# Depthwise convolution of the last two chunk pairs: new tap schedules, with part of the final pair's taps done as diagonal matmuls on TensorE

A Trainium2 kernel in raw Bass, reviewed for correctness before it was run.

## The reference

~~~python
import numpy as np
import jax
import jax.numpy as jnp
def _softmax(x, axis=-1):
    return jax.nn.softmax(x, axis=axis)
def _gelu(x):
    return jax.nn.gelu(x, approximate=True)
def _silu(x):
    return jax.nn.silu(x)
def _sigmoid(x):
    return jax.nn.sigmoid(x)
def _layernorm(x, axis=-1, eps=1e-05):
    m = jnp.mean(x, axis=axis, keepdims=True)
    v = jnp.var(x, axis=axis, keepdims=True)
    return (x - m) / jnp.sqrt(v + eps)
def _scatter_add(tgt, idx, src, axis=0):
    return tgt.at[idx].add(src)
def _segment_sum(src, seg, n):
    return jax.ops.segment_sum(src, seg, n)
kernel_name = 'mk_cond_resid_d4_seqx_r4_3834bb'
def setup_inputs(seed: int=0):
    np.random.seed(seed)
    _w = jnp.asarray
    def _rec_inputs():
        import jax
        import jax.numpy as jnp
        _rk = jax.random.key(seed)
        x = -0.000125 + 0.9999 * jax.random.normal(jax.random.fold_in(_rk, 1), (32, 256, 256), jnp.float32)
        _lenS = 256 - jax.random.randint(jax.random.fold_in(_rk, 7), (32,), 0, max(1, 256 // 4) + 1, jnp.int32)
        _lenS2 = 256 - jax.random.randint(jax.random.fold_in(_rk, 8), (32,), 0, max(1, 256 // 4) + 1, jnp.int32)
        cond_1024 = -0.00493535 + 1.00056 * jax.random.normal(jax.random.fold_in(_rk, 11), (32, 256), jnp.float32)
        return (x, cond_1024)
    x, cond_1024 = _rec_inputs()
    def _L0_cond_setup():
        import jax, jax.numpy as jnp
        import numpy as np
        key = jax.random.key(seed)
        k1, k2, k3, k4 = jax.random.split(key, 4)
        B, T, I, H = (64, 128, 256, 256)
        X = jax.random.normal(k1, (B, T, I), dtype=jnp.float32)
        hs = jax.random.normal(k2, (B, H), dtype=jnp.float32)
        Wx = jax.random.normal(k3, (H, I), dtype=jnp.float32) * 0.02
        Wh = jax.random.normal(k4, (H, H), dtype=jnp.float32) * 0.02
        return {'X': X, 'hs': hs, 'Wx': Wx, 'Wh': Wh}
    _L0_cond_all = _L0_cond_setup()
    _L0_cond_in = {k: v for k, v in _L0_cond_all.items() if k in ('Wx', 'Wh')}
    del _L0_cond_all
    def _L1_cond_setup():
        import jax, jax.numpy as jnp
        import numpy as np
        from jax import lax
        ALPHA_LO = float(np.exp(-1.0 / 5.0))
        ALPHA_HI = float(np.exp(-1.0 / 25.0))
        THRESHOLD = 1.0
        @jax.custom_vjp
        def spike_boxcar(x):
            return (x > 0).astype(x.dtype)
        def _spike_fwd(x):
            return (spike_boxcar(x), x)
        def _spike_bwd(x, g):
            mask = ((x > -0.5) & (x <= 0.5)).astype(g.dtype)
            return (g * mask,)
        spike_boxcar.defvjp(_spike_fwd, _spike_bwd)
        key = jax.random.key(seed)
        kx, kW, kV, ka, ku, ks = jax.random.split(key, 6)
        B, T, I, H = (64, 250, 256, 256)
        x = jax.random.normal(kx, (B, T, I), dtype=jnp.float32)
        W = jax.random.normal(kW, (H, I), dtype=jnp.float32) / np.sqrt(I)
        V = jnp.linalg.qr(jax.random.normal(kV, (H, H), dtype=jnp.float32))[0]
        alpha = jax.random.uniform(ka, (H,), dtype=jnp.float32, minval=ALPHA_LO, maxval=ALPHA_HI)
        ut0 = jax.random.uniform(ku, (B, H), dtype=jnp.float32)
        st0 = jax.random.uniform(ks, (B, H), dtype=jnp.float32)
        return {'x': x, 'W': W, 'V': V, 'alpha': alpha, 'ut0': ut0, 'st0': st0}
    _L1_cond_all = _L1_cond_setup()
    _L1_cond_in = {k: v for k, v in _L1_cond_all.items() if k in ('W', 'V', 'alpha')}
    del _L1_cond_all
    def _L2_cond_setup():
        import jax, jax.numpy as jnp
        import numpy as np
        D_MODEL = 256
        D_FF = 1024
        N_EXPERTS = 8
        TOP_K = 2
        N_SHARED = 2
        B, T = (4, 512)
        key = jax.random.key(seed)
        ks = jax.random.split(key, 9)
        Hs = D_FF // 2
        Hr = D_FF // 4
        inp = {'x': jax.random.normal(ks[0], (B, T, D_MODEL), dtype=jnp.float32), 't_emb': jax.random.normal(ks[1], (B, D_MODEL), dtype=jnp.float32), 'W_router': 0.01 * jax.random.normal(ks[2], (N_EXPERTS, 2 * D_MODEL), dtype=jnp.float32), 'router_bias': jnp.zeros((N_EXPERTS,), dtype=jnp.float32), 's_w1': 0.02 * jax.random.normal(ks[3], (N_SHARED, Hs, D_MODEL), dtype=jnp.float32), 's_w3': 0.02 * jax.random.normal(ks[4], (N_SHARED, Hs, D_MODEL), dtype=jnp.float32), 's_w2': 0.02 * jax.random.normal(ks[5], (N_SHARED, D_MODEL, Hs), dtype=jnp.float32), 'r_w1': 0.02 * jax.random.normal(ks[6], (N_EXPERTS, Hr, D_MODEL), dtype=jnp.float32), 'r_w2': 0.02 * jax.random.normal(ks[7], (N_EXPERTS, D_MODEL, Hr), dtype=jnp.float32)}
        return inp
    _L2_cond_all = _L2_cond_setup()
    _L2_cond_in = {k: v for k, v in _L2_cond_all.items() if k in ('W_router', 'router_bias', 's_w1', 's_w3', 's_w2', 'r_w1', 'r_w2')}
    del _L2_cond_all
    def _L3_cond_setup():
        import jax, jax.numpy as jnp
        import numpy as np
        key = jax.random.key(seed)
        ks = jax.random.split(key, 8)
        B, L, D, N, K = (4, 1024, 256, 64, 4)
        return {'x': jax.random.normal(ks[0], (B, L, D), dtype=jnp.float32), 'conv_w': jax.random.normal(ks[1], (K, 1, D), dtype=jnp.float32) * 0.1, 'conv_b': jnp.zeros((D,), dtype=jnp.float32), 'Wp': jax.random.normal(ks[2], (D, 2 * N), dtype=jnp.float32) * (1.0 / np.sqrt(D)), 'bp': jnp.zeros((2 * N,), dtype=jnp.float32), 'Ws': jax.random.normal(ks[3], (D, N), dtype=jnp.float32) * (1.0 / np.sqrt(D)), 'bs': jnp.zeros((N,), dtype=jnp.float32), 'A_log': jax.random.normal(ks[4], (N,), dtype=jnp.float32) * 0.02, 'dt_log': jax.random.normal(ks[5], (N,), dtype=jnp.float32) * 0.02, 'Wo': jax.random.normal(ks[6], (N, D), dtype=jnp.float32) * (1.0 / np.sqrt(N)), 'bo': jnp.zeros((D,), dtype=jnp.float32)}
    _L3_cond_all = _L3_cond_setup()
    _L3_cond_in = {k: v for k, v in _L3_cond_all.items() if k in ('conv_b', 'Wp', 'bp', 'Ws', 'bs', 'A_log', 'dt_log', 'Wo', 'bo')}
    del _L3_cond_all
    return {'x': x, 'cond_1024': cond_1024, 'L0_cond_Wx': _L0_cond_in['Wx'], 'L0_cond_Wh': _L0_cond_in['Wh'], 'L1_cond_W': _L1_cond_in['W'], 'L1_cond_V': _L1_cond_in['V'], 'L1_cond_alpha': _L1_cond_in['alpha'], 'L2_cond_W_router': _L2_cond_in['W_router'], 'L2_cond_router_bias': _L2_cond_in['router_bias'], 'L2_cond_s_w1': _L2_cond_in['s_w1'], 'L2_cond_s_w3': _L2_cond_in['s_w3'], 'L2_cond_s_w2': _L2_cond_in['s_w2'], 'L2_cond_r_w1': _L2_cond_in['r_w1'], 'L2_cond_r_w2': _L2_cond_in['r_w2'], 'L3_cond_conv_b': _L3_cond_in['conv_b'], 'L3_cond_Wp': _L3_cond_in['Wp'], 'L3_cond_bp': _L3_cond_in['bp'], 'L3_cond_Ws': _L3_cond_in['Ws'], 'L3_cond_bs': _L3_cond_in['bs'], 'L3_cond_A_log': _L3_cond_in['A_log'], 'L3_cond_dt_log': _L3_cond_in['dt_log'], 'L3_cond_Wo': _L3_cond_in['Wo'], 'L3_cond_bo': _L3_cond_in['bo']}
def reference(x, cond_1024, L0_cond_Wx, L0_cond_Wh, L1_cond_W, L1_cond_V, L1_cond_alpha, L2_cond_W_router, L2_cond_router_bias, L2_cond_s_w1, L2_cond_s_w3, L2_cond_s_w2, L2_cond_r_w1, L2_cond_r_w2, L3_cond_conv_b, L3_cond_Wp, L3_cond_bp, L3_cond_Ws, L3_cond_bs, L3_cond_A_log, L3_cond_dt_log, L3_cond_Wo, L3_cond_bo):
    import jax
    import jax.numpy as jnp
    def _L0_cond_ref(X, hs, Wx, Wh):
        import jax, jax.numpy as jnp
        import numpy as np
        def step(h, x_t):
            h_next = jnp.tanh(x_t @ Wx.T + h @ Wh.T)
            return (h_next, h)
        _, hs_seq = jax.lax.scan(step, hs, jnp.swapaxes(X, 0, 1))
        return jnp.swapaxes(hs_seq, 0, 1)
    def _L1_cond_ref(x, W, V, alpha, ut0, st0):
        import jax, jax.numpy as jnp
        import numpy as np
        from jax import lax
        ALPHA_LO = float(np.exp(-1.0 / 5.0))
        ALPHA_HI = float(np.exp(-1.0 / 25.0))
        THRESHOLD = 1.0
        @jax.custom_vjp
        def spike_boxcar(x):
            return (x > 0).astype(x.dtype)
        def _spike_fwd(x):
            return (spike_boxcar(x), x)
        def _spike_bwd(x, g):
            mask = ((x > -0.5) & (x <= 0.5)).astype(g.dtype)
            return (g * mask,)
        spike_boxcar.defvjp(_spike_fwd, _spike_bwd)
        Wx = jnp.einsum('bti,hi->bth', x, W)
        a = jnp.clip(alpha, ALPHA_LO, ALPHA_HI)
        H = V.shape[0]
        Vz = V * (1.0 - jnp.eye(H, dtype=V.dtype))
        def step(carry, wx_t):
            ut, st = carry
            ut = a * (ut - st) + (1.0 - a) * (wx_t + st @ Vz)
            st = spike_boxcar(ut - THRESHOLD)
            return ((ut, st), st)
        Wx_t = jnp.swapaxes(Wx, 0, 1)
        _, s = lax.scan(step, (ut0, st0), Wx_t)
        return jnp.swapaxes(s, 0, 1)
    def _L2_cond_ref(x, t_emb, W_router, router_bias, s_w1, s_w3, s_w2, r_w1, r_w2):
        import jax, jax.numpy as jnp
        import numpy as np
        D_MODEL = 256
        D_FF = 1024
        N_EXPERTS = 8
        TOP_K = 2
        N_SHARED = 2
        B, T = (4, 512)
        Bn, Tn, C = x.shape
        N = Bn * Tn
        x_flat = x.reshape(N, C)
        t_flat = jnp.broadcast_to(t_emb[:, None, :], (Bn, Tn, C)).reshape(N, C)
        shared_out = jnp.zeros_like(x_flat)
        for e in range(N_SHARED):
            h = jax.nn.silu(x_flat @ s_w1[e].T) * (x_flat @ s_w3[e].T)
            shared_out = shared_out + h @ s_w2[e].T
        shared_out = shared_out / N_SHARED
        router_in = jnp.concatenate([x_flat, t_flat], axis=-1)
        s = jax.nn.sigmoid((router_in @ W_router.T).astype(jnp.float32))
        sel_scores = s + router_bias
        _, topk_idx = jax.lax.top_k(sel_scores, TOP_K)
        s_sel = jnp.take_along_axis(s, topk_idx, axis=1)
        denom = jnp.sum(s_sel, axis=1, keepdims=True)
        gates = jnp.where(denom > 1e-09, s_sel / (denom + 1e-09), 1.0 / TOP_K).astype(x.dtype)
        gates_full = jnp.sum(jax.nn.one_hot(topk_idx, N_EXPERTS, dtype=x.dtype) * gates[..., None], axis=1)
        routed_out = jnp.zeros_like(x_flat)
        for e in range(N_EXPERTS):
            h = jax.nn.gelu(x_flat @ r_w1[e].T, approximate=False)
            routed_out = routed_out + h @ r_w2[e].T * gates_full[:, e:e + 1]
        out = (shared_out + routed_out) / (N_SHARED + TOP_K)
        return out.reshape(Bn, Tn, C)
    def _L3_cond_ref(x, conv_w, conv_b, Wp, bp, Ws, bs, A_log, dt_log, Wo, bo):
        import jax, jax.numpy as jnp
        import numpy as np
        B, L, D = x.shape
        K = conv_w.shape[0]
        N = Ws.shape[1]
        x_pad = jnp.pad(x, ((0, 0), (K - 1, 0), (0, 0)))
        conv = conv_b + sum((x_pad[:, k:k + L, :] * conv_w[k, 0] for k in range(K)))
        proj = conv @ Wp + bp
        B_t = jax.nn.softplus(proj[..., :N])
        C_t = jnp.tanh(proj[..., N:])
        u = x @ Ws + bs
        A = -jax.nn.softplus(A_log)
        dt = jax.nn.softplus(dt_log)
        decay = 1.0 + dt * A
        def step(state, inputs):
            u_t, b_t, c_t = inputs
            state = decay * state + dt * b_t * u_t
            return (state, c_t * state)
        init = jnp.zeros((B, N), dtype=x.dtype)
        xs = tuple((jnp.swapaxes(a, 0, 1) for a in (u, B_t, C_t)))
        _, ys = jax.lax.scan(step, init, xs, unroll=4)
        y = jnp.swapaxes(ys, 0, 1)
        return y @ Wo + bo
    x = x + _L0_cond_ref(x, cond_1024, L0_cond_Wx, L0_cond_Wh)
    x = x + _L1_cond_ref(x, L1_cond_W, L1_cond_V, L1_cond_alpha, cond_1024, cond_1024)
    x = x + _L2_cond_ref(x, cond_1024, L2_cond_W_router, L2_cond_router_bias, L2_cond_s_w1, L2_cond_s_w3, L2_cond_s_w2, L2_cond_r_w1, L2_cond_r_w2)
    x = x + _L3_cond_ref(x, cond_1024[:, None, :], L3_cond_conv_b, L3_cond_Wp, L3_cond_bp, L3_cond_Ws, L3_cond_bs, L3_cond_A_log, L3_cond_dt_log, L3_cond_Wo, L3_cond_bo)
    return x
_drawn_inputs = setup_inputs
def setup_inputs(seed=0):
    import zlib
    import numpy as np
    out = dict(_drawn_inputs(seed))
    spreads = {'L2_cond_router_bias': (0.0, 0.334),
     'L3_cond_conv_b': (0.0, 0.1),
     'L3_cond_bp': (0.0, 0.288),
     'L3_cond_bs': (0.0, 0.1),
     'L3_cond_bo': (0.0, 0.554)}
    factors = {'L1_cond_V': 8.0,
     'L2_cond_W_router': 4.022,
     'L2_cond_s_w1': 5.747,
     'L2_cond_s_w3': 5.64,
     'L2_cond_s_w2': 5.716,
     'L2_cond_r_w1': 2.674,
     'L3_cond_A_log': 5.662,
     'L3_cond_dt_log': 4.039}
    for name, (base, spread) in spreads.items():
        noise = np.random.default_rng([zlib.crc32(name.encode()), seed]).standard_normal(out[name].shape)
        drawn = base * np.exp(spread * noise) if base else spread * noise
        out[name] = jnp.asarray(drawn.astype(out[name].dtype))
    for name, factor in factors.items():
        out[name] = (out[name] * factor).astype(out[name].dtype)
    return out
~~~

## The kernel before

This version passed the check below.

Parts that the change does not touch are left out, as marked.

~~~python
from contextlib import ExitStack
import concourse.bass as bass
from concourse import mybir
ALU = mybir.AluOpType
ACT = mybir.ActivationFunctionType
AX_X = mybir.AxisListType.X
F32 = mybir.dt.float32
F16 = mybir.dt.float16
U32 = mybir.dt.uint32
P = 128
B, T, D = 32, 256, 256
KD = D // P
N_SHARED, FF_SHARED = 2, 512
N_ROUTED, FF_ROUTED = 8, 256
N_STATE = 64
TAPS = B
STEPS = 8
TOK = STEPS * B
CHUNKS = T // STEPS
PAIRS = CHUNKS // 2
PAIR = 2 * TOK
HIST = (TAPS - 1) * B
QB = TOK // P
SHARED_UNITS = N_SHARED * FF_SHARED // (2 * P)
UNITS = SHARED_UNITS + N_ROUTED
BANKS = 4
LAG = 4
CHAIN_AT = 1
W_SCALE = 64.0
H_SCALE = 16.0
Y_SCALE = 1.0 / (W_SCALE * H_SCALE)
LAYER = 4.0
HIDS = 3
SPLITS = 6
GATE_OPS, CHOICE_OPS = 22, 12
HIST_TAPS = (HIST - PAIR) // B + 1
TAP_OPS = KD * TAPS
POST_OPS = 5
_SMALL = [
# ... lines 40 to 46 left out
SMALL = {}
# ... lines 48 to 51 left out
SMALL_COLS = _at
FIRST_COLS = SMALL["w"][0]
# ... lines 54 to 56 left out
BIG_COLS = RW2 + N_ROUTED * KD * FF_ROUTED
STAGE = 1024
STAGES = BIG_COLS // STAGE
STAGE_BUFS = 4
STAGE_SLOTS = [9, 12, 21, 22] + [2 * 12 + j for j in range(STAGES - 4)]
A_LO = 0.8187307530779818
A_HI = 0.9607894391523232
def last_user(m):
    use = lambda j: 2 * j + 1 if j < SHARED_UNITS else SHARED_UNITS + j
    before = use(m) - BANKS
    if before < 0:
        before += 2 * SHARED_UNITS + N_ROUTED
        return (before // 2 if before < 2 * SHARED_UNITS else before - SHARED_UNITS) - UNITS
    return before // 2 if before < 2 * SHARED_UNITS else before - SHARED_UNITS
_TAPS = [0, 0, 0, 0, 0, 5, 5, 2, 2, 3, 3, 3,
         7, 2, 2, 3, 1, 1, 1, 1, 1, 3, 2, 3,
         7, 2, 2, 3]
assert sum(_TAPS) == TAP_OPS and len(_TAPS) <= 2 * UNITS + LAG
def taps_at(slot):
    done = sum(_TAPS[:slot])
    return range(done, done + (_TAPS[slot] if slot < len(_TAPS) else 0))
class Turn:
    def __init__(self, i):
        self.i = i
    def chunk(self, offset):
        return self.i * 2 + offset
    def has(self, offset):
        return not isinstance(self.i, int) or 0 <= 2 * self.i + offset < CHUNKS
    def at(self, i):
        return isinstance(self.i, int) and self.i == i
    def has_pair(self, offset):
        return not isinstance(self.i, int) or 0 <= self.i + offset < PAIRS
X2_AT = 8
X1_AT = 9
CONV_AT = 4
POST_AT = (5, 6)
SCAN_AT = 5
OUT_AT = (7, 9)
SHIFT_AT = (4, 5, 6)
FIRST_TURN, LAST_TURN = 4, PAIRS - 1
TURNS = PAIRS + 3
def run_turns(engine, body, first=FIRST_TURN, last=LAST_TURN):
    for i in range(first):
        body(Turn(i))
    with engine.Fori(first, last + 1) as i:
        body(Turn(i))
    for i in range(last + 1, TURNS):
        body(Turn(i))
def slot_stage(t, hf, m):
    slot = (t.i * 2 + hf) * UNITS + m if isinstance(t.i, int) else -1
    return STAGE_SLOTS.index(slot) if slot in STAGE_SLOTS else -1
def wait(engine, sem, value):
    if not isinstance(value, int) or value > 0:
        engine.wait_ge(sem, value)
def build(nc: bass.Bass, x_t: bass.AP, small_w: bass.AP, big_w: bass.AP, out_t: bass.AP, gates_dram: bass.AP):
    with ExitStack() as ctx:
        def sb(name, shape, dt=F32):
            return ctx.enter_context(nc.sbuf_tensor(name, shape, dt))
        def psum(name, shape):
            return ctx.enter_context(nc.psum_tensor(name, shape, F32))
        def sem(name):
            return ctx.enter_context(nc.semaphore(name))
# ... lines 119 to 157 left out
        state_ln = sb("state_ln", [N_STATE, 2])
        state_sp = sb("state_sp", [N_STATE, 2])
        step_a = sb("step_a", [N_STATE, 1])
        decay = sb("decay", [N_STATE, 1])
        decay_run = sb("decay_run", [N_STATE, B, 2 * STEPS])
        w_out_dt = sb("w_out_dt", [N_STATE, D])
        x_in = [sb(f"x_in{p}", [P, KD, TOK]) for p in range(2)]
        h_rnn = [sb(f"h_rnn{p}", [P, KD, TOK]) for p in range(2)]
        x_split = [[sb(f"x_split{p}{j}", [P, KD, TOK], F16) for j in range(2)] for p in range(2)]
        h_split = [[sb(f"h_split{p}{j}", [P, KD, TOK], F16) for j in range(2)] for p in range(2)]
        x1_split = [[sb(f"x1_split{p}{j}", [P, KD, TOK], F16) for j in range(2)] for p in range(2)]
        x1 = [sb(f"x1_{p}", [P, KD, TOK]) for p in range(2)]
        u_mem = sb("u_mem", [P, KD, B])
        spikes = [sb(f"spikes{p}", [P, KD, TOK], F16) for p in range(2)]
        x2 = [sb(f"x2_{p}", [P, KD, TOK]) for p in range(2)]
        x2_split = [[sb(f"x2_split{p}{j}", [P, KD, TOK], F16) for j in range(2)] for p in range(2)]
        act_f = [sb(f"act_f{j}", [P, 2, TOK]) for j in range(2)]
        hid = [sb(f"hid{j}", [P, 2, TOK]) for j in range(HIDS)]
        hid_hi = [sb(f"hid_hi{j}", [P, 2, TOK], F16) for j in range(SPLITS)]
        hid_lo = [sb(f"hid_lo{j}", [P, 2, TOK], F16) for j in range(SPLITS)]
        gates = [sb(f"gates{p}", [P, QB, N_ROUTED]) for p in range(2)]
        gates_all = [sb(f"gates_all{p}", [P, TOK, N_ROUTED])[:] for p in range(2)]
        logits = sb("logits", [P, QB, N_ROUTED])
        half_scores = sb("half_scores", [P, QB, N_ROUTED])
        scores = sb("scores", [P, QB, N_ROUTED])
# ... lines 183 to 225 left out
        rnn_sums, h_ready, h_hi_done, h_lo_done = sem("rnn_sums"), sem("h_ready"), sem("h_hi_done"), sem("h_lo_done")
        x1_done, x1_hi_done, x1_lo_done = sem("x1_done"), sem("x1_hi_done"), sem("x1_lo_done")
        spike_sums, membrane, spiked = sem("spike_sums"), sem("membrane"), sem("spiked")
        x2_done, x2_hi_done, x2_lo_done = sem("x2_done"), sem("x2_hi_done"), sem("x2_lo_done")
        router_sums, gate_ops, scored = sem("router_sums"), sem("gate_ops"), sem("scored")
        gates_stored = sem("gates_stored")
        gates_loaded = [sem(f"gates_loaded{p}") for p in range(2)]
        hidden, activated = sem("hidden"), sem("activated")
        evacuated, gated = sem("evacuated"), sem("gated")
        hi_done, lo_done, summed = sem("hi_done"), sem("lo_done"), sem("summed")
        x3_done, hist_moved, hist_ready = sem("x3_done"), sem("hist_moved"), sem("hist_ready")
        taps_done, conv_copied = sem("taps_done"), sem("conv_copied")
        post_sums, post_copied, post_act = sem("post_sums"), sem("post_copied"), sem("post_act")
        post_ops, out_sums, out_done = sem("post_ops"), sem("out_sums"), sem("out_done")
        out_stored = sem("out_stored")
        cols = [slice(s * B, (s + 1) * B) for s in range(STEPS)]
        halves = [slice(q * TOK, (q + 1) * TOK) for q in range(2)]
        PREP_OPS = 17
        block = ctx.enter_context(nc.Block())
        @block.sync
        def _(sp):
            sp.dma_start(small[:, 0:FIRST_COLS], small_w[:, 0:FIRST_COLS]).then_inc(first_loaded, 16)
            for c in range(2):
                sp.dma_start(x_in[c][:], x_t[:, :, c * TOK:(c + 1) * TOK]).then_inc(x_loaded[c], 16)
            sp.dma_start(small[:, FIRST_COLS:], small_w[:, FIRST_COLS:]).then_inc(small_loaded, 16)
            for j in range(STAGE_BUFS):
                sp.dma_start(stage[j], big_w[:, j * STAGE:(j + 1) * STAGE]).then_inc(stage_loaded[j], 16)
            def turn(t):
                for hf in range(2):
                    if t.has(hf - 2):
# ... lines 256 to 258 left out
                        sp.wait_ge(gates_stored, 16 * (c + 1))
                        wait(sp, gated, N_ROUTED * (c - 1))
                        sp.dma_start(gates_all[hf], gates_dram[hf].rearrange("(o n) e -> o n e", o=1).broadcast_to((P, TOK, N_ROUTED))).then_inc(gates_loaded[hf], 16)
                    if t.has(hf) and t.has(hf + 2):
                        c = t.chunk(hf)
                        sp.wait_ge(x1_done, c + 1)
                        sp.dma_start(x_in[hf][:], x_t[:, :, bass.ds((c + 2) * TOK, TOK)]).then_inc(x_loaded[hf], 16)
                    if hf == 1 and t.has_pair(-3):
                        for q in range(2):
# ... lines 268 to 270 left out
            run_turns(sp, turn, last=LAST_TURN - 1)
            sp.wait_ge(out_stored, 16 * CHUNKS)
        @block.tensor
        def _(pe):
            PASSES = ((0, 0), (0, 1), (1, 0))
            def products(out, pairs, first=True):
                last = None
                for j, (w, v) in enumerate(pairs):
# ... lines 279 to 324 left out
            def turn(t):
                for hf in range(2):
                    for m in range(UNITS):
# ... lines 328 to 358 left out
                        if m == 0 and t.has(hf - 2):
                            c = t.chunk(hf - 2)
                            wait(pe, gate_ops, GATE_OPS * (c - 1) + 1)
                            if hf == 1 and t.has_pair(-3):
                                pe.wait_ge(post_copied, 3 * t.chunk(-4))
                            if hf == 0 and t.has_pair(-4):
                                pe.wait_ge(out_done, KD * t.chunk(-6))
                            for q in range(QB):
                                last = products(ps_misc[:, 0, q * N_ROUTED:(q + 1) * N_ROUTED],
                                                [(x2_split[hf][a][:, k, q * P:(q + 1) * P], router_split[b][:, k, :])
                                                 for k in range(KD) for a, b in PASSES], first=q == 0)
                            last.then_inc(router_sums, 1)
                        if m == 0 and t.has(hf):
                            c = t.chunk(hf)
                            pe.wait_ge(x_lo_done, c + 1)
                            wait(pe, h_ready, STEPS * c)
                            project(ps_rnn, every, wx_split, x_split[hf], every, first=True)
                        if m == 0 and t.has(hf - 1):
                            c = t.chunk(hf - 1)
                            if t.at(0):
                                pe.wait_ge(prep, PREP_OPS)
                            pe.wait_ge(x1_lo_done, c + 1)
                            wait(pe, spiked, STEPS * c)
                            project(ps_spike, every, w_spike_split, x1_split[1 - hf], every, first=True)
                        if hf == 0 and m in POST_AT and t.has_pair(-3):
                            j, q = t.i - 3, POST_AT.index(m)
                            pe.wait_ge(conv_copied, 2 * j + q + 1)
                            if q == 0:
                                pe.wait_ge(gate_ops, GATE_OPS * t.chunk(-2) + 1 if t.has(-2) else GATE_OPS * CHUNKS)
                                wait(pe, out_done, KD * 2 * j)
                            else:
                                pe.wait_ge(post_copied, 3 * (2 * j + 1))
                            products(ps_misc[:, 0, :], [(proj[:, k, :], convolved[:, k, halves[q]]) for k in range(KD)])
                            products(ps_misc[0:N_STATE, 1, :], [(skip[:, k, :], hist[:, k, HIST + q * TOK:HIST + (q + 1) * TOK]) for k in range(KD)], first=False).then_inc(post_sums, 1)
                        if hf == 1 and m in OUT_AT and t.has_pair(-3):
                            j, q = t.i - 3, OUT_AT.index(m)
                            if q == 0:
                                pe.wait_ge(post_copied, 3 * (2 * j + 2))
                                if t.has(-1):
                                    pe.wait_ge(gate_ops, GATE_OPS * t.chunk(-1) + 1)
                                pe.wait_ge(post_ops, POST_OPS * (j + 1))
                            else:
                                pe.wait_ge(out_done, KD * (2 * j + 1))
                            for mt in range(KD):
                                last = products(ps_misc[:, mt, :], [(w_out_dt[:, mt * P:(mt + 1) * P], y_t[:, halves[q]])], first=mt == 0)
                            last.then_inc(out_sums, 1)
            run_turns(pe, turn)
        @block.scalar
        def _(act):
            nc.scalar.preload_act_table_set("gelu_and_others")
            def state_logs():
                nc.scalar.preload_act_table_set("natural_log_exp_and_others")
                nc.scalar.activation(state_abs[:], logs[0:N_STATE, :], ACT.Abs).then_inc(prep_act, 1)
                act.wait_ge(prep_act, 1)
                nc.scalar.activation(state_exp[:], state_abs[:], ACT.Exp, scale=-1.0).then_inc(prep_act, 1)
                act.wait_ge(prep_act, 2)
                nc.scalar.activation(state_ln[:], state_exp[:], ACT.Ln, bias=1.0).then_inc(prep_act, 1)
# ... lines 416 to 420 left out
            def weight_stage(j):
                act.wait_ge(stage_loaded[j % STAGE_BUFS], 16 * (j // STAGE_BUFS + 1))
                nc.scalar.activation(w_hi[:, j * STAGE:(j + 1) * STAGE], stage[j % STAGE_BUFS], ACT.Copy, scale=W_SCALE).then_inc(stage_hi, 1)
            def turn(t):
                for hf in range(2):
                    for m in range(UNITS):
# ... lines 427 to 429 left out
                        if m == 0 and t.has(hf):
                            act.wait_ge(x_loaded[hf], 16 * (t.i + 1))
                            nc.scalar.activation(x_split[hf][0][:], x_in[hf][:], ACT.Copy).then_inc(x_hi_done, 1)
                        if 0 <= s < STEPS and t.has(hf):
                            c = t.chunk(hf)
                            act.wait_ge(rnn_sums, STEPS * c + s + 1)
                            to, at = (hf, cols[s + 1]) if s < STEPS - 1 else (1 - hf, cols[0])
                            nc.scalar.activation(h_split[to][0][:, :, at], ps_rnn[:, :, cols[s]], ACT.Tanh, scale=1.0 / W_SCALE).then_inc(h_hi_done, 1)
                            if s == STEPS - 1:
                                wait(act, x1_done, c)
                            nc.scalar.activation(h_rnn[to][:, :, at], ps_rnn[:, :, cols[s]], ACT.Tanh, scale=1.0 / W_SCALE).then_inc(h_ready, 1)
                        if m == X2_AT + 1 and t.has(hf - 1):
                            c = t.chunk(hf - 1)
                            act.wait_ge(x2_done, c + 1)
                            wait(act, hidden, UNITS * (c - 1))
                            nc.scalar.activation(x2_split[1 - hf][0][:], x2[1 - hf][:], ACT.Copy).then_inc(x2_hi_done, 1)
                        if m >= 1 and t.has(hf - 2) or m == 0 and t.has(hf - 3):
# ... lines 447 to 450 left out
                            else:
                                act.wait_ge(gated, N_ROUTED * c + n - SHARED_UNITS + 1)
                            wait(act, summed, UNITS * c + n - SPLITS + 1)
                            nc.scalar.activation(hid_hi[n % SPLITS][:], hid[n % HIDS][:], ACT.Copy).then_inc(hi_done, 1)
                        if hf == 0 and m - 1 in POST_AT and t.has_pair(-3):
                            j, q = t.i - 3, POST_AT.index(m - 1)
                            act.wait_ge(post_sums, 2 * j + q + 1)
                            if q == 0:
                                wait(act, post_ops, POST_OPS * j)
                            nc.scalar.activation(z_b[:, halves[q]], ps_misc[0:N_STATE, 0, :], ACT.Identity, bias=proj_bias[0:N_STATE, :]).then_inc(post_copied, 1)
                            nc.scalar.activation(c_t[:, halves[q]], ps_misc[N_STATE:P, 0, :], ACT.Tanh, bias=proj_bias[N_STATE:P, :]).then_inc(post_copied, 1)
                            nc.scalar.activation(u_t[:, halves[q]], ps_misc[0:N_STATE, 1, :], ACT.Identity, bias=skip_bias[0:N_STATE, :]).then_inc(post_copied, 1)
                        if hf == 1 and m == 0 and t.has_pair(-3):
                            j = t.i - 3
                            act.wait_ge(post_copied, 3 * (2 * j + 2))
                            nc.scalar.activation(z_soft[:], z_b[:], ACT.Abs).then_inc(post_act, 1)
                            nc.scalar.preload_act_table_set("natural_log_exp_and_others")
                            act.wait_ge(post_act, 3 * j + 1)
                            nc.scalar.activation(z_soft[:], z_soft[:], ACT.Exp, scale=-1.0).then_inc(post_act, 1)
                            act.wait_ge(post_act, 3 * j + 2)
                            nc.scalar.activation(z_soft[:], z_soft[:], ACT.Ln, bias=1.0).then_inc(post_act, 1)
                            if not t.has(hf - 2):
                                nc.scalar.preload_act_table_set("gelu_and_others")
                        if m == 0 and t.has(hf - 2):
                            nc.scalar.preload_act_table_set("silu_and_others")
                        if hf == 0 and m == CONV_AT and t.has_pair(-3):
                            j = t.i - 3
                            act.wait_ge(taps_done, TAP_OPS * (j + 1))
                            for q in range(2):
                                nc.scalar.activation(convolved[:, :, halves[q]], conv[:, :, halves[q]], ACT.Copy).then_inc(conv_copied, 1)
                        if m == SHARED_UNITS and t.has(hf - 2):
                            nc.scalar.preload_act_table_set("gelu_and_others")
                        if t.has(hf - 2):
                            c = t.chunk(hf - 2)
                            if m == 1:
                                act.wait_ge(gate_ops, GATE_OPS * c + 1)
                                nc.scalar.activation(half_scores[:], logits[:], ACT.Tanh, scale=0.5).then_inc(scored, 1)
                            act.wait_ge(hidden, UNITS * c + m + 1)
                            if m < SHARED_UNITS:
                                wait(act, evacuated, SHARED_UNITS * c + m - 1)
                                nc.scalar.activation(act_f[m % 2][:], ps_hid[(2 * m) % BANKS][:], ACT.Silu, scale=1.0 / W_SCALE).then_inc(activated, 1)
                            else:
                                act.wait_ge(lo_done, UNITS * c + m - HIDS + 1)
                                nc.scalar.activation(hid[m % HIDS][:], ps_hid[(SHARED_UNITS + m) % BANKS][:], ACT.Gelu, scale=1.0 / W_SCALE).then_inc(activated, 1)
                        n = slot_stage(t, hf, m)
                        if n >= 1 and n + STAGE_BUFS - 1 < STAGES:
# ... lines 497 to 499 left out
                        if hf == 0 and m in SHIFT_AT and t.has_pair(-2):
                            j, part_ = t.i - 2, SHIFT_AT.index(m)
                            mid = HIST // 2
                            if part_ == 0:
                                if t.at(2):
                                    act.wait_ge(hist_zeroed, 1)
                                wait(act, taps_done, TAP_OPS * j)
                                nc.scalar.activation(hist[:, :, 0:mid], hist[:, :, PAIR:PAIR + mid], ACT.Copy).then_inc(hist_moved, 1)
                            if part_ == 1:
                                act.wait_ge(hist_moved, 2 * j + 1)
                                wait(act, out_done, KD * 2 * (j - 1))
                                nc.scalar.activation(hist[:, :, mid:HIST], hist[:, :, PAIR + mid:PAIR + HIST], ACT.Copy).then_inc(hist_moved, 1)
                            if part_ == 2:
                                act.wait_ge(x3_done, 2 * (j + 1))
                                act.wait_ge(hist_moved, 2 * j + 2)
                                wait(act, post_sums, 2 * j)
                                nc.scalar.activation(hist[:, :, HIST:], x3_new[:], ACT.Copy).then_inc(hist_ready, 1)
                        if m == X1_AT + 1 and t.has(hf):
                            c = t.chunk(hf)
# ... lines 519 to 523 left out
        def _(dve):
# ... lines 525 to 529 left out
            n_rnn = [0]
            def split(halves_, source, scale, count):
                count(nc.vector.tensor_scalar(halves_[0][:], source, scale, None, ALU.mult))
                count(nc.vector.scalar_tensor_tensor(halves_[1][:], source, scale, halves_[0][:], ALU.mult, ALU.subtract))
# ... lines 534 to 537 left out
            dve.wait_ge(first_loaded, 16)
            nc.vector.tensor_copy(h_rnn[0][:, :, cols[0]], cond).then_inc(h_start, 1)
            split(cond_split, cond, 1.0, rnn_prepared)
            split(wx_split, wx, W_SCALE, rnn_prepared)
            split(wh_split, wh, W_SCALE, rnn_prepared)
            nc.vector.tensor_scalar(u_mem[:], cond, W_SCALE, None, ALU.mult).then_inc(rnn_weights, 1)
            dve.wait_ge(small_loaded, 16)
            prepared(nc.vector.tensor_scalar(a_col[:], alpha_col[:, :, 0], A_LO, A_HI, ALU.max, ALU.min))
# ... lines 546 to 559 left out
            prepared(nc.vector.tensor_copy(cond_logits[:], ps_misc[:, 0, 0:N_ROUTED]))
            assert n_prep[0] == PREP_OPS
            def last_layer_constants():
                dve.wait_ge(prep_act, 3)
                prepared(nc.vector.scalar_tensor_tensor(state_sp[:], logs[0:N_STATE, :], 0.0, state_ln[:], ALU.max, ALU.add))
                prepared(nc.vector.tensor_tensor(step_a[:], state_sp[:, 0:1], state_sp[:, 1:2], ALU.mult))
                prepared(nc.vector.tensor_scalar(decay[:], step_a[:], -1.0, 1.0, ALU.mult, ALU.add))
                prepared(nc.vector.memset(decay_run[:], 1.0))
                prepared(nc.vector.tensor_scalar(decay_run[:], decay_run[:], decay[:, 0:1], None, ALU.mult))
                prepared(nc.vector.memset(decay_run[:, :, 0:1], 0.0))
                prepared(nc.vector.tensor_scalar(w_out_dt[:], w_out[0:N_STATE, :], state_sp[:, 1:2], None, ALU.mult))
                prepared(nc.vector.memset(state[:], 0.0))
            def weight_stage(j):
                dve.wait_ge(stage_hi, j + 1)
                nc.vector.scalar_tensor_tensor(w_lo[:, j * STAGE:(j + 1) * STAGE], stage[j % STAGE_BUFS], W_SCALE,
                                               w_hi[:, j * STAGE:(j + 1) * STAGE], ALU.mult, ALU.subtract).then_inc(stage_lo, 1)
            def spike_step(c, s, par):
                dve.wait_ge(spike_sums, STEPS * c + s + 1)
                for kd in range(KD):
                    nc.vector.scalar_tensor_tensor(u_mem[:, kd, :], u_mem[:, kd, :], a_col[:, kd:kd + 1], ps_spike[:, kd, cols[s]], ALU.mult, ALU.add).then_inc(membrane, 1)
                if s == 0:
                    wait(dve, x2_done, c - 1)
                dve.wait_ge(membrane, KD * (STEPS * c + s + 1))
                nc.vector.tensor_scalar(spikes[par][:, :, cols[s]], u_mem[:], W_SCALE, None, ALU.is_gt).then_inc(spiked, 1)
            def unit_evacuate(c, m):
                wait(dve, lo_done, UNITS * c + m - HIDS + 1)
                dve.wait_ge(activated, UNITS * c + m + 1)
                nc.vector.scalar_tensor_tensor(hid[m % HIDS][:], ps_hid[(2 * m + 1) % BANKS][:], H_SCALE / (N_SHARED * LAYER * W_SCALE),
                                               act_f[m % 2][:], ALU.mult, ALU.mult).then_inc(evacuated, 1)
            def choose_experts(c, between):
# ... lines 590 to 593 left out
                def settle():
                    between()
                    dve.wait_ge(gate_ops, GATE_OPS * c + done[0])
                def hold():
                    nc.vector.memset(dve_hold[:], 0.0)
# ... lines 599 to 619 left out
            def make_gates(c, par, between):
# ... lines 621 to 624 left out
                def settle():
                    between()
                    dve.wait_ge(gate_ops, GATE_OPS * c + done[0])
                dve.wait_ge(gate_ops, GATE_OPS * c + CHOICE_OPS)
                step(nc.vector.tensor_tensor(picked[:], chosen[:], scores[:], ALU.mult))
# ... lines 630 to 637 left out
                step(nc.vector.tensor_scalar(gate_even[:], denom_ok[:], -0.5 * unit, 0.5 * unit, ALU.mult, ALU.add))
                settle()
                step(nc.vector.scalar_tensor_tensor(gate_scale[:], denom_inv[:], unit, denom_ok[:], ALU.mult, ALU.mult))
                settle()
                for q in range(QB):
                    step(nc.vector.tensor_scalar(gate_a[:, q, :], scores[:, q, :], gate_scale[:, q:q + 1], gate_even[:, q:q + 1], ALU.mult, ALU.add))
                settle()
                wait(dve, gates_stored, 16 * (c - 1))
                step(nc.vector.tensor_tensor(gates[par][:], gate_a[:], chosen[:], ALU.mult))
                assert done[0] == GATE_OPS, done[0]
            def tap(j, n):
                k, kd = n // KD, n % KD
                window = hist[:, kd, k * B:k * B + PAIR]
                if k == 0:
                    if kd == 0:
                        dve.wait_ge(hist_moved, 2 * (j + 1))
                        wait(dve, conv_copied, 2 * j)
                    ins = nc.vector.tensor_scalar(conv[:, kd, :], window, cond[:, kd, 0:1], conv_bias[:, kd:kd + 1], ALU.mult, ALU.add)
                else:
                    if k == HIST_TAPS and kd == 0:
                        dve.wait_ge(hist_ready, j + 1)
                    dve.wait_ge(taps_done, TAP_OPS * j + n - KD + 1)
                    ins = nc.vector.scalar_tensor_tensor(conv[:, kd, :], window, cond[:, kd, k:k + 1], conv[:, kd, :], ALU.mult, ALU.add)
                ins.then_inc(taps_done, 1)
            by_time = lambda ap: ap.rearrange("p (t b) -> p t b", b=B)
            turned = lambda ap: ap[:].rearrange("p b t -> p t b")
            def driven(j, between):
                dve.wait_ge(post_act, 3 * (j + 1))
                nc.vector.scalar_tensor_tensor(b_t[:], z_b[:], 0.0, z_soft[:], ALU.max, ALU.add).then_inc(post_ops, 1)
                between()
                dve.wait_ge(post_ops, POST_OPS * j + 1)
                nc.vector.tensor_tensor(turned(drive), by_time(b_t[:]), by_time(u_t[:]), ALU.mult).then_inc(post_ops, 1)
            def scan(j, between):
                dve.wait_ge(post_ops, POST_OPS * j + 2)
                nc.vector.scalar_tensor_tensor(drive[:, :, 0], state[:, :, 2 * STEPS - 1], decay[:, 0:1], drive[:, :, 0], ALU.mult, ALU.add).then_inc(post_ops, 1)
                between()
                dve.wait_ge(post_ops, POST_OPS * j + 3)
                nc.vector.tensor_tensor_scan(state[:].rearrange("p b t -> p (b t)"), decay_run[:].rearrange("p b t -> p (b t)"),
                                             drive[:].rearrange("p b t -> p (b t)"), 0.0, ALU.mult, ALU.add).then_inc(post_ops, 1)
            def read_out(j):
                dve.wait_ge(post_ops, POST_OPS * j + 4)
                wait(dve, out_sums, 2 * j)
                nc.vector.tensor_tensor(by_time(y_t[:]), by_time(c_t[:]), turned(state), ALU.mult).then_inc(post_ops, 1)
            def turn(t):
                for hf in range(2):
                    for m in range(UNITS):
                        s = m - CHAIN_AT
                        if m == 1 and t.has(hf - 2):
                            c = t.chunk(hf - 2)
                            dve.wait_ge(router_sums, c + 1)
                            wait(dve, scored, c)
                            nc.vector.scalar_tensor_tensor(logits[:], ps_misc[:, 0, 0:QB * N_ROUTED].rearrange("p (q e) -> p q e", q=QB), 1.0 / W_SCALE,
                                                           cond_logits[:].rearrange("p (q e) -> p q e", q=1).broadcast_to((P, QB, N_ROUTED)), ALU.mult, ALU.add).then_inc(gate_ops, 1)
                        if m == LAG and t.has(hf - 3):
                            c = t.chunk(hf - 3)
                            dve.wait_ge(summed, UNITS * (c + 1))
                            wait(dve, hist_ready, t.i - 2 + hf)
                            nc.vector.scalar_tensor_tensor(x3_new[:, :, halves[1 - hf]], ps_y[:], Y_SCALE, x2[1 - hf][:], ALU.mult, ALU.add).then_inc(x3_done, 1)
                        if 0 <= s < STEPS and t.has(hf - 1):
                            spike_step(t.chunk(hf - 1), s, 1 - hf)
                        todo = [(t.i - 2, n) for n in taps_at(UNITS * hf + m)] if t.has_pair(-2) else []
                        if t.has_pair(-3):
                            todo = [(t.i - 3, n) for n in taps_at(UNITS * hf + m + 2 * UNITS)] + todo
                        def next_tap():
                            if todo:
                                tap(*todo.pop(0))
                        if m == 2 and t.has(hf - 2):
                            make_gates(t.chunk(hf - 2), hf, next_tap)
                        next_tap()
                        if m >= 1 and t.has(hf - 2) or m == 0 and t.has(hf - 3):
                            c = t.chunk(hf - 2) if m else t.chunk(hf - 3)
                            n = (m - 1) % UNITS
                            dve.wait_ge(hi_done, UNITS * c + n + 1)
                            nc.vector.tensor_tensor(hid_lo[n % SPLITS][:], hid[n % HIDS][:], hid_hi[n % SPLITS][:], ALU.subtract).then_inc(lo_done, 1)
                        if m == 1 and t.has(hf - 2):
                            choose_experts(t.chunk(hf - 2), next_tap)
                        if hf == 1 and m == SCAN_AT and t.has_pair(-3):
                            driven(t.i - 3, next_tap)
                        if hf == 1 and m == SCAN_AT + 1 and t.has_pair(-3):
                            scan(t.i - 3, next_tap)
                        if hf == 1 and m == SCAN_AT + 2 and t.has_pair(-3):
                            read_out(t.i - 3)
                        while todo:
                            next_tap()
                        if m < SHARED_UNITS and t.has(hf - 2):
                            unit_evacuate(t.chunk(hf - 2), m)
                        n = slot_stage(t, hf, m)
# ... lines 725 to 728 left out
                        if hf == 1 and m - 1 in OUT_AT and t.has_pair(-3):
                            j, q = t.i - 3, OUT_AT.index(m - 1)
                            dve.wait_ge(out_sums, 2 * j + q + 1)
                            wait(dve, out_stored, 16 * (2 * j))
                            at = HIST
                            if t.has_pair(-2):
                                dve.wait_ge(hist_ready, j + 2)
                                at = HIST - PAIR
                            for kd in range(KD):
                                nc.vector.scalar_tensor_tensor(out_sb[q][:, kd, :], ps_misc[:, kd, :], out_bias[:, kd:kd + 1],
                                                               hist[:, kd, at + q * TOK:at + (q + 1) * TOK], ALU.add, ALU.add).then_inc(out_done, 1)
            run_turns(dve, turn)
        @block.gpsimd
        def _(pool):
            pool.wait_ge(h_start, 1)
            def turn(t):
                for hf in range(2):
                    for m in range(UNITS):
                        s = m - CHAIN_AT
                        if t.at(1) and hf == 1 and m == 1:
                            pool.wait_ge(stage_hi, STAGES)
                            pool.wait_ge(stage_lo, STAGES)
                            nc.gpsimd.memset(hist[:], 0.0).then_inc(hist_zeroed, 1)
                        if m == 0 and t.has(hf):
                            pool.wait_ge(x_hi_done, t.chunk(hf) + 1)
# ... lines 754 to 785 left out
def kernel(**inputs):
# ... lines 787 to 801 left out
    parts = {
# ... lines 803 to 806 left out
        "cond4": rows(np.tile(c.T, (1, P // B))), "router": rows(a["L2_cond_W_router"].T),
        "router_bias": everywhere(np.tile(a["L2_cond_router_bias"], QB)),
# ... lines 809 to 821 left out
    args = [nc.dram_tensor(n, v.shape, F32, kind="ExternalInput").ap() for n, v in arrays.items()]
    args.append(nc.dram_tensor("out_t", (P, KD, T * B), F32, kind="ExternalOutput").ap())
    args.append(nc.dram_tensor("gates_scratch", (2, TOK, N_ROUTED), F32, kind="Internal").ap())
# ... lines 825 to 829 left out
~~~

## The change

The drain turns are bound by VectorE, which runs all 64 convolution tap ops of each pair. The change gives the second-to-last pair an earlier tap schedule. For the last pair it moves the 16 oldest taps (32 ops) to TensorE as matmuls with diagonal weights, which ScalarE builds in the idle `x_in` buffers from an identity and which accumulate in the idle `ps_hid` banks. VectorE runs the remaining 32 ops, starting its own sum at tap 16 with the bias, and then adds the two partial sums into `convolved`.

~~~diff
--- before.py
+++ after.py
@@ -67,15 +67,43 @@
     if before < 0:
         before += 2 * SHARED_UNITS + N_ROUTED
         return (before // 2 if before < 2 * SHARED_UNITS else before - SHARED_UNITS) - UNITS
     return before // 2 if before < 2 * SHARED_UNITS else before - SHARED_UNITS
+X2_AT = 8
+X1_AT = 9
+CONV_AT = 4
+POST_AT = (5, 6)
+SCAN_AT = 5
+OUT_AT = (7, 9)
+SHIFT_AT = (4, 5, 6)
 _TAPS = [0, 0, 0, 0, 0, 5, 5, 2, 2, 3, 3, 3,
          7, 2, 2, 3, 1, 1, 1, 1, 1, 3, 2, 3,
          7, 2, 2, 3]
-assert sum(_TAPS) == TAP_OPS and len(_TAPS) <= 2 * UNITS + LAG
-def taps_at(slot):
-    done = sum(_TAPS[:slot])
-    return range(done, done + (_TAPS[slot] if slot < len(_TAPS) else 0))
+_TAPS_LATE = [0, 0, 0, 0, 0, 5, 5, 2, 2, 3, 3, 3,
+              7, 3, 3, 4, 3, 3, 3, 3, 3, 3, 2, 3,
+              1]
+_TAPS_LAST = [0, 0, 0, 0, 0, 0, 2, 6, 6, 6, 6, 6]
+PE_TAP_OPS = TAP_OPS // 2
+DIAGONALS = 8
+PE_TAPS_AT = 6
+assert sum(_TAPS) == sum(_TAPS_LATE) == TAP_OPS and sum(_TAPS_LAST) == TAP_OPS - PE_TAP_OPS
+assert PE_TAP_OPS <= KD * HIST_TAPS and len(_TAPS) <= 2 * UNITS + CONV_AT
+def taps_at(slot, pair):
+    table, first = _TAPS, 0
+    if pair == PAIRS - 2:
+        table = _TAPS_LATE
+    if pair == PAIRS - 1:
+        table, first = _TAPS_LAST, PE_TAP_OPS
+    done = first + sum(table[:slot])
+    return range(done, done + (table[slot] if slot < len(table) else 0))
+def pe_taps_at(m):
+    n = -(-PE_TAP_OPS // (UNITS - PE_TAPS_AT))
+    return range(n * (m - PE_TAPS_AT), min(PE_TAP_OPS, n * (m - PE_TAPS_AT + 1))) if m >= PE_TAPS_AT else ()
+def diagonals_at(m):
+    if m == 0:
+        return range(DIAGONALS)
+    taps = pe_taps_at(m)
+    return range(min(PE_TAP_OPS, taps[0] + DIAGONALS), min(PE_TAP_OPS, taps[-1] + 1 + DIAGONALS)) if taps else ()
 class Turn:
     def __init__(self, i):
         self.i = i
     def chunk(self, offset):
@@ -85,15 +113,8 @@
     def at(self, i):
         return isinstance(self.i, int) and self.i == i
     def has_pair(self, offset):
         return not isinstance(self.i, int) or 0 <= self.i + offset < PAIRS
-X2_AT = 8
-X1_AT = 9
-CONV_AT = 4
-POST_AT = (5, 6)
-SCAN_AT = 5
-OUT_AT = (7, 9)
-SHIFT_AT = (4, 5, 6)
 FIRST_TURN, LAST_TURN = 4, PAIRS - 1
 TURNS = PAIRS + 3
 def run_turns(engine, body, first=FIRST_TURN, last=LAST_TURN):
     for i in range(first):
@@ -166,8 +187,10 @@
         x_split = [[sb(f"x_split{p}{j}", [P, KD, TOK], F16) for j in range(2)] for p in range(2)]
         h_split = [[sb(f"h_split{p}{j}", [P, KD, TOK], F16) for j in range(2)] for p in range(2)]
         x1_split = [[sb(f"x1_split{p}{j}", [P, KD, TOK], F16) for j in range(2)] for p in range(2)]
         x1 = [sb(f"x1_{p}", [P, KD, TOK]) for p in range(2)]
+        diagonal = lambda n: x_in[n % DIAGONALS // 4][:].rearrange("p k (h n) -> p (k h) n", h=2)[:, n % 4, :]
+        eye = on_diag[:, 0, 0:P]
         u_mem = sb("u_mem", [P, KD, B])
         spikes = [sb(f"spikes{p}", [P, KD, TOK], F16) for p in range(2)]
         x2 = [sb(f"x2_{p}", [P, KD, TOK]) for p in range(2)]
         x2_split = [[sb(f"x2_split{p}{j}", [P, KD, TOK], F16) for j in range(2)] for p in range(2)]
@@ -234,8 +257,9 @@
         evacuated, gated = sem("evacuated"), sem("gated")
         hi_done, lo_done, summed = sem("hi_done"), sem("lo_done"), sem("summed")
         x3_done, hist_moved, hist_ready = sem("x3_done"), sem("hist_moved"), sem("hist_ready")
         taps_done, conv_copied = sem("taps_done"), sem("conv_copied")
+        diagonals, tap_sums = sem("diagonals"), sem("tap_sums")
         post_sums, post_copied, post_act = sem("post_sums"), sem("post_copied"), sem("post_act")
         post_ops, out_sums, out_done = sem("post_ops"), sem("out_sums"), sem("out_done")
         out_stored = sem("out_stored")
         cols = [slice(s * B, (s + 1) * B) for s in range(STEPS)]
@@ -389,8 +413,19 @@
                             else:
                                 pe.wait_ge(post_copied, 3 * (2 * j + 1))
                             products(ps_misc[:, 0, :], [(proj[:, k, :], convolved[:, k, halves[q]]) for k in range(KD)])
                             products(ps_misc[0:N_STATE, 1, :], [(skip[:, k, :], hist[:, k, HIST + q * TOK:HIST + (q + 1) * TOK]) for k in range(KD)], first=False).then_inc(post_sums, 1)
+                        if t.at(TURNS - 2) and hf == 0:
+                            for n in pe_taps_at(m):
+                                k, kd = n // KD, n % KD
+                                if n == 0:
+                                    pe.wait_ge(activated, UNITS * CHUNKS)
+                                    pe.wait_ge(hist_moved, 2 * PAIRS)
+                                pe.wait_ge(diagonals, n + 1)
+                                for q in range(2):
+                                    last = nc.tensor.matmul(ps_hid[q][:, kd, :], diagonal(n), hist[:, kd, k * B + q * TOK:k * B + (q + 1) * TOK],
+                                                            start=n == 0, stop=n >= PE_TAP_OPS - KD, skip_group_check=True)
+                                last.then_inc(tap_sums, 1)
                         if hf == 1 and m in OUT_AT and t.has_pair(-3):
                             j, q = t.i - 3, OUT_AT.index(m)
                             if q == 0:
                                 pe.wait_ge(post_copied, 3 * (2 * j + 2))
@@ -472,9 +507,15 @@
                             if not t.has(hf - 2):
                                 nc.scalar.preload_act_table_set("gelu_and_others")
                         if m == 0 and t.has(hf - 2):
                             nc.scalar.preload_act_table_set("silu_and_others")
-                        if hf == 0 and m == CONV_AT and t.has_pair(-3):
+                        if t.at(TURNS - 2) and hf == 0:
+                            for n in diagonals_at(m):
+                                if n == 0:
+                                    act.wait_ge(x1_done, CHUNKS)
+                                wait(act, tap_sums, n - DIAGONALS + 1)
+                                nc.scalar.activation(diagonal(n), eye, ACT.Identity, scale=cond[:, n % KD, n // KD:n // KD + 1]).then_inc(diagonals, 1)
+                        if hf == 0 and m == CONV_AT and t.has_pair(-3) and not t.at(TURNS - 1):
                             j = t.i - 3
                             act.wait_ge(taps_done, TAP_OPS * (j + 1))
                             for q in range(2):
                                 nc.scalar.activation(convolved[:, :, halves[q]], conv[:, :, halves[q]], ACT.Copy).then_inc(conv_copied, 1)
@@ -568,8 +609,9 @@
                 prepared(nc.vector.tensor_scalar(decay_run[:], decay_run[:], decay[:, 0:1], None, ALU.mult))
                 prepared(nc.vector.memset(decay_run[:, :, 0:1], 0.0))
                 prepared(nc.vector.tensor_scalar(w_out_dt[:], w_out[0:N_STATE, :], state_sp[:, 1:2], None, ALU.mult))
                 prepared(nc.vector.memset(state[:], 0.0))
+                prepared(nc.vector.tensor_scalar(eye, off_diag[:, 0, 0:P], -1.0, 1.0, ALU.mult, ALU.add))
             def weight_stage(j):
                 dve.wait_ge(stage_hi, j + 1)
                 nc.vector.scalar_tensor_tensor(w_lo[:, j * STAGE:(j + 1) * STAGE], stage[j % STAGE_BUFS], W_SCALE,
                                                w_hi[:, j * STAGE:(j + 1) * STAGE], ALU.mult, ALU.subtract).then_inc(stage_lo, 1)
@@ -646,18 +688,23 @@
                 step(nc.vector.tensor_tensor(gates[par][:], gate_a[:], chosen[:], ALU.mult))
                 assert done[0] == GATE_OPS, done[0]
             def tap(j, n):
                 k, kd = n // KD, n % KD
+                last = isinstance(j, int) and j == PAIRS - 1
+                first = PE_TAP_OPS if last else 0
                 window = hist[:, kd, k * B:k * B + PAIR]
-                if k == 0:
-                    if kd == 0:
+                if n < first + KD:
+                    if kd == 0 and last:
+                        dve.wait_ge(hist_ready, j + 1)
+                        wait(dve, conv_copied, 2 * j)
+                    elif kd == 0:
                         dve.wait_ge(hist_moved, 2 * (j + 1))
                         wait(dve, conv_copied, 2 * j)
                     ins = nc.vector.tensor_scalar(conv[:, kd, :], window, cond[:, kd, 0:1], conv_bias[:, kd:kd + 1], ALU.mult, ALU.add)
                 else:
-                    if k == HIST_TAPS and kd == 0:
+                    if k == HIST_TAPS and kd == 0 and not last:
                         dve.wait_ge(hist_ready, j + 1)
-                    dve.wait_ge(taps_done, TAP_OPS * j + n - KD + 1)
+                    dve.wait_ge(taps_done, TAP_OPS * j + n - first - KD + 1)
                     ins = nc.vector.scalar_tensor_tensor(conv[:, kd, :], window, cond[:, kd, k:k + 1], conv[:, kd, :], ALU.mult, ALU.add)
                 ins.then_inc(taps_done, 1)
             by_time = lambda ap: ap.rearrange("p (t b) -> p t b", b=B)
             turned = lambda ap: ap[:].rearrange("p b t -> p t b")
@@ -694,11 +741,12 @@
                             wait(dve, hist_ready, t.i - 2 + hf)
                             nc.vector.scalar_tensor_tensor(x3_new[:, :, halves[1 - hf]], ps_y[:], Y_SCALE, x2[1 - hf][:], ALU.mult, ALU.add).then_inc(x3_done, 1)
                         if 0 <= s < STEPS and t.has(hf - 1):
                             spike_step(t.chunk(hf - 1), s, 1 - hf)
-                        todo = [(t.i - 2, n) for n in taps_at(UNITS * hf + m)] if t.has_pair(-2) else []
+                        pair = t.i if isinstance(t.i, int) else 0
+                        todo = [(t.i - 2, n) for n in taps_at(UNITS * hf + m, pair - 2)] if t.has_pair(-2) else []
                         if t.has_pair(-3):
-                            todo = [(t.i - 3, n) for n in taps_at(UNITS * hf + m + 2 * UNITS)] + todo
+                            todo = [(t.i - 3, n) for n in taps_at(UNITS * hf + m + 2 * UNITS, pair - 3)] + todo
                         def next_tap():
                             if todo:
                                 tap(*todo.pop(0))
                         if m == 2 and t.has(hf - 2):
@@ -708,8 +756,14 @@
                             c = t.chunk(hf - 2) if m else t.chunk(hf - 3)
                             n = (m - 1) % UNITS
                             dve.wait_ge(hi_done, UNITS * c + n + 1)
                             nc.vector.tensor_tensor(hid_lo[n % SPLITS][:], hid[n % HIDS][:], hid_hi[n % SPLITS][:], ALU.subtract).then_inc(lo_done, 1)
+                        if t.at(TURNS - 1) and hf == 0 and m == CONV_AT:
+                            dve.wait_ge(tap_sums, PE_TAP_OPS)
+                            dve.wait_ge(taps_done, TAP_OPS * PAIRS - PE_TAP_OPS)
+                            dve.wait_ge(post_sums, CHUNKS - 2)
+                            for q in range(2):
+                                nc.vector.tensor_tensor(convolved[:, :, halves[q]], conv[:, :, halves[q]], ps_hid[q][:], ALU.add).then_inc(conv_copied, 1)
                         if m == 1 and t.has(hf - 2):
                             choose_experts(t.chunk(hf - 2), next_tap)
                         if hf == 1 and m == SCAN_AT and t.has_pair(-3):
                             driven(t.i - 3, next_tap)
~~~

## The check

The check is the build for the chip, then a run in the instruction-level simulator with its race detector on. The run must end, and the outputs must be finite and agree with the reference within bounds. The ways it can end:

A. it passes
B. a data race: two accesses to the same memory (SBUF, PSUM or DRAM) that nothing orders, a PSUM bank conflict among them
C. a semaphore race: a wait that different increments can meet, or an increment or clear that is not ordered with a wait and can change what the wait sees
D. deadlock or hang: instructions wait on each other for ever, whether the build finds the cycle, the simulator stops, or the run times out
E. NaN or inf turns up in an output or on the way
F. wrong values: finite, but they differ from the reference by more than the check allows
G. a read of memory that was never written or still holds another tile's data, or an access out of bounds
H. the build refuses the kernel: no space, an operand or instruction that the hardware rules do not allow, or a check of the builder such as low-precision accumulation
I. the chip stops the program with an error

## The review, before the run

Numbers used: `UNITS`=12, `PAIRS`=16, `CHUNKS`=32, `TURNS`=19, `TAP_OPS`=64, `PE_TAP_OPS`=32, `HIST`=992, `PAIR`=512. `t.at(TURNS - 2)` is turn 17 and `t.at(TURNS - 1)` is turn 18.

**Schedules.** `_TAPS` sums to 64, `_TAPS_LATE` to 23+40+1=64, and `_TAPS_LAST` to 2+5·6=32. In the loop `pair` is 0, so `taps_at` sees -2 or -3 and keeps `_TAPS`. Pair 14 uses the late table in turns 16 and 17. Pair 15 runs n=32..63 in turn 17 and nothing in turn 18. Safe.

**Diagonal slots.** `pe_taps_at` gives 0–5, 6–11, …, 30–31 for m=6..11. `diagonals_at` gives 0–7 at m=0, then 8–13, 14–19, 20–25 and 26–31. Slot reuse waits on `tap_sums >= n - 7`, which is exactly the previous user of the slot. The first write waits `act.wait_ge(x1_done, CHUNKS)`, the same release that the `x_in` DMA already relies on. Safe.

**`eye`.** VectorE writes it in `last_layer_constants`, long before turn 17. ScalarE has since waited on many later VectorE increments such as `taps_done`. The allocation of `on_diag` is not shown, which leaves a small doubt.

**PSUM.** `activated >= 384` covers the last ScalarE reads of banks 0 and 1 (units 8 and 9). VectorE's reads of bank 1 precede later hidden matmuls there. `start=n==0` clears the `has_written` bits of the whole bank, not its data, as the Trainium skill's "PSUM — Partial Sum Buffer" describes. So n=1 overwrites columns 256–511, and later taps accumulate. VectorE reads only after `tap_sums >= 32`.

**`hist`.** TensorE reads at most column 15·32+512=992, the moved part, after `hist_moved >= 32`. ScalarE's third shift part writes only from column 992 on.

**Deadlock.** At m=6 of turn 17, ScalarE does the q=0 post copies before diagonals 8–13. TensorE's q=1 post needs those copies, then it runs taps 0–5, which release the diagonals. ScalarE then reaches `hist_ready` = 16, and VectorE's n=32 proceeds. No cycle.

**Semaphore counts.** `taps_done` ends at 960+32=992, which equals `TAP_OPS * PAIRS - PE_TAP_OPS`. For n=34 the wait is 960+1. `conv_copied` gets 30 increments from ScalarE and 2 from VectorE. VectorE's come after its waits on `conv_copied >= 30` and `post_sums >= 30`, so `conv_copied >= 31` has only one possible source. The `post_sums` wait also protects `convolved` from being overwritten while pair 14's matmuls read it.

**Operands.** The final `tensor_tensor` has one SBUF and one PSUM input, both [128, 2, 256]. The diagonals are float32 like `hist`, and the scale is a per-partition column.

**Values: the least trusted place, `tap` for the last pair.** The opening branch was `if k == 0` and is now `if n < first + KD`. For j=15, `first`=32, so n=32 and 33 take it with k=16. The window follows k: `window = hist[:, kd, k * B:k * B + PAIR]`. The weight does not:

`nc.vector.tensor_scalar(conv[:, kd, :], window, cond[:, kd, 0:1], conv_bias[:, kd:kd + 1], ...)`

The literal `0:1` was right only while the branch implied k=0. Here tap 16's window is multiplied by `cond_1024[0]` instead of `cond_1024[16]`.

TensorE correctly applies taps 0–15 through `scale=cond[:, n % KD, n // KD:n // KD + 1]`, so row 0 is used twice and row 16 never. The bias is added once, as it should be.

**Size of the error.** `conv` in the last 16 time steps is off by x3·(cond[0] − cond[16]), about 1.4 times x3. The full sum is about √32 times x3, so the error is near 25 percent of it. `Wp` is scaled by 1/√D, so `proj` moves by more than 1. That goes through softplus and tanh into `y`, then through `Wo` into the output. Elements at t ≥ 240 move by amounts comparable to one, far beyond rounding. Everything stays finite, and no ordering rule is broken.

Chances: A 3%, B 2%, C 1%, D 1%, E 0.5%, F 91%, G 0.5%, H 0.5%, I 0.5%.

Forecast: F.

## The result

The version gave wrong values.

~~~text
output 0 (32, 256, 256): relative error 1.315e-01 (under 2e-2 is asked for); farthest at (24, 241, 38): 25.059785842895508 for -21.66077995300293
~~~

## The repair

A later version passed the same check. Against the failing version:

~~~diff
--- before.py
+++ after.py
@@ -693,19 +693,19 @@
                 first = PE_TAP_OPS if last else 0
                 window = hist[:, kd, k * B:k * B + PAIR]
                 if n < first + KD:
                     if kd == 0 and last:
                         dve.wait_ge(hist_ready, j + 1)
                         wait(dve, conv_copied, 2 * j)
                     elif kd == 0:
                         dve.wait_ge(hist_moved, 2 * (j + 1))
                         wait(dve, conv_copied, 2 * j)
-                    ins = nc.vector.tensor_scalar(conv[:, kd, :], window, cond[:, kd, 0:1], conv_bias[:, kd:kd + 1], ALU.mult, ALU.add)
+                    ins = nc.vector.tensor_scalar(conv[:, kd, :], window, cond[:, kd, k:k + 1], conv_bias[:, kd:kd + 1], ALU.mult, ALU.add)
                 else:
                     if k == HIST_TAPS and kd == 0 and not last:
                         dve.wait_ge(hist_ready, j + 1)
                     dve.wait_ge(taps_done, TAP_OPS * j + n - first - KD + 1)
                     ins = nc.vector.scalar_tensor_tensor(conv[:, kd, :], window, cond[:, kd, k:k + 1], conv[:, kd, :], ALU.mult, ALU.add)
                 ins.then_inc(taps_done, 1)
             by_time = lambda ap: ap.rearrange("p (t b) -> p t b", b=B)
             turned = lambda ap: ap[:].rearrange("p b t -> p t b")
             def driven(j, between):
~~~

## Why

The fault is an operand that stayed constant when its branch became more general. Before the change, the opening op of each pair stood under `if k == 0:` and read its weight as `cond[:, kd, 0:1]`. Under that condition the literal 0 and the tap index k were the same number.

The change replaces the condition with `if n < first + KD:`, where `first = PE_TAP_OPS if last else 0`. `PE_TAP_OPS` is 64 // 2 = 32 and `KD` is 2. For pair 15, VectorE's ops run from n=32 to n=63, and the branch takes n=32 and n=33. From `k, kd = n // KD, n % KD` both have k=16, with kd 0 and 1.

The data operand follows k, because `window = hist[:, kd, k * B:k * B + PAIR]` starts at column 512. The weight operand does not, because it still reads `cond[:, kd, 0:1]`. VectorE therefore multiplies tap 16's window by row 0 of the condition.

TensorE's side is indexed correctly: `scale=cond[:, n % KD, n // KD:n // KD + 1]` for n=0..31 applies rows 0 to 15. The remaining VectorE ops use `cond[:, kd, k:k + 1]` for k=17..31. In total row 0 is used twice and row 16 never. The reference multiplies window k by `conv_w[k, 0]`, so each conv value of the last pair is off by x3 · (cond[0] − cond[16]) at its channel.

The error passes through `convolved` into `proj`, then through softplus and tanh into the state and the output. Pair 15 holds chunks 30 and 31, which are time steps 240 to 255. Pairs 0 to 14 have `first` equal to 0 and keep k=0 in this branch, so their weight is right. The tool's farthest element, (24, 241, 38), has time index 241 and lies inside that range. Nothing is unordered, unwritten or infinite, so the check first fails on the comparison, with a relative error of 1.315e-01 against 2e-2.

The repair changes one expression, `cond[:, kd, 0:1]` to `cond[:, kd, k:k + 1]`. For pairs 0 to 14 the value is the same as before. For pair 15 the op now reads row 16, so each of the 32 rows is used once. This cures the fault, since the sum computed is now the reference's sum and no bound or check was altered.

Every other part of the change stands unaltered in the passing version: the new schedules, the diagonals, the PSUM accumulation, the moved `conv_copied` increments and the waits. None of them had to change for the check to pass. The bias column in the same instruction was already right, because it is added once in either case.

The shown text does not say how the relative error is formed, nor how the difference of about 47 at the farthest element builds up from the conv error. The repaired version's own error is not given beyond the fact that it passed.

## On a chip

The same harm would come about on a chip: the instruction names a legal but wrong column of `cond`, so the last 16 time steps would come out finite and wrong with no error raised. This rests on the code alone; no chip run is shown.

## The review in hindsight

The review named the right line and the right letter. The deciding step was to compare the two operands of the widened branch for j=15: "The window follows k", while "The literal `0:1` was right only while the branch implied k=0." Working out n=32 and 33 as k=16 turned that into a definite claim, that row 0 is used twice and row 16 never. The repair replaces exactly that literal.

The prediction that elements at t ≥ 240 move fits the reported element at time index 241.

One estimate was too low for the farthest element; the typical error is not shown. The review says the elements move "by amounts comparable to one", whereas the farthest element differs by about 47 (25.06 against −21.66). The step was taken from the relative size of the conv error without following the scale of x3, u and the scan state. It did not matter for the forecast, since an error of order one was already judged far beyond rounding.

The closed suspicions (schedules, slot reuse, PSUM start flag, semaphore counts, no cycle) agree with the repaired version, which keeps all of that code and passes.

## What to carry to other kernels

When a branch condition is widened from one index value to a range, look at every literal in its body that stood for that value. Substitute the first new index into each operand separately: here the data window moved with k while the weight column stayed at 0. When a sum is split over two engines, list which terms each engine applies and check that every term, and the bias, occurs exactly once.
